# A change to a kernel

A Trainium2 kernel in raw Bass. Each change is traced through the code before it is run; then its result is given, and at the end why.

## The inputs

From the reference program:

~~~python
kernel_name = 'mk_gnn_ffn_d1_gnn_r16_15f1ed'
~~~

The reference program's inputs, by name, type and shape:

~~~text
x: float32 [3125, 256]
src: int32 [50000]
dst: int32 [50000]
L0_gnn_W: float32 [256, 2048]
L0_gnn_att_src: float32 [8, 256]
L0_gnn_att_dst: float32 [8, 256]
L0_gnn_bias: float32 [256]
L0_ffn_router_w: float32 [8, 256]
L0_ffn_w1: float32 [8, 256, 256]
L0_ffn_b1: float32 [8, 256]
L0_ffn_w2: float32 [8, 256, 256]
L0_ffn_b2: float32 [8, 256]
~~~

## The kernel

This version passes the check below. Parts that the changes do not touch are left out, as marked.

~~~python
from contextlib import ExitStack
import concourse.bass as bass
from concourse import mybir
F32 = mybir.dt.float32
I32 = mybir.dt.int32
U8 = mybir.dt.uint8
ALU = mybir.AluOpType
ACT = mybir.ActivationFunctionType
AX_X = mybir.AxisListType.X
PE, POOL, SP = mybir.EngineType.PE, mybir.EngineType.Pool, mybir.EngineType.SP
P = 128
BIG = 1e30
# ... lines 13 to 15 left out
ACT_ROWS = 2
RSQRT_MAGIC = float(0x5F3759DF)
NEWTON_STEPS = 3
EXP_LOW = -87.0
LOG2E = 1.4426950408889634
ROUND = 12582912.0
EXP2_COEF = [1.53533621e-04, 1.33988746e-03, 9.61843736e-03, 5.55033247e-02, 2.40226479e-01, 6.93147203e-01]
CHUNKS = 16
BLK = 128
GROUP_KB = 3
GROUP_PLAN = ((3, 16),) * 7 + ((2, 16), (2, 12))
QUAD = 4
WORDS = 4
HOME = 32
UNIT = 2
SPREAD = 20
OVER = SPREAD - UNIT
SLOTS = HOME + OVER
ACC_RING = 3
SPREAD_RING = 8
# ... lines 36 to 43 stand in the diff
FIRST_JOBS = 21
ACT_WEIGHTS = FIRST_JOBS
LAST_SENDS = {3: (20, 21), 4: (22,), 5: (23,), 6: (24,)}
SPANS_BEHIND = 9
BASE_STORES = ((1, 5), (5, 9), (9, 13), (13, 17), (17, 20))
TN_RING = 10
TN_NEAR = 2
RAW_RING = 3
AGG_RING = 3
EARLY = 2
XS_RING = 18
XS_FIRST = 10
FILLS_AHEAD_OF = XS_RING
Y_RING = 5
CLOSE = Y_RING - 1
def gat_moe_kernel(nc, x, src, dst, W, att_src, att_dst, gnn_bias, router_w, w1, b1, w2, b2, out):
    N, D = x.shape
    E = src.shape[0]
    H, C = att_src.shape
    NX = router_w.shape[0]
    TILES = -(-N // P)
    FULL = N // P
    LAST = N - FULL * P
    NB = -(-E // (BLK * 2 * QUAD)) * 2 * QUAD
# ... lines 68 to 74 left out
    NS = TILES * HOMES
# ... lines 76 to 96 left out
    ROW = D + H
# ... lines 98 to 100 left out
    node_table = nc.dram_tensor("node_table", [TILES * P, ROW], F32).ap()
# ... lines 102 to 118 left out
    with ExitStack() as ctx:
# ... lines 120 to 136 left out
        xT = ring[:, o:o + TILES * D].rearrange("p (t d) -> p t d", d=D)
# ... lines 138 to 185 left out
        home_f, first_f, even_f, slot_f, last_home_f, extra_f, row_f, extra_sum, first_row, last_row = (
# ... lines 187 to 238 left out
        ident = sb("ident", [P, P])
# ... lines 240 to 262 left out
        step_cols = sb("step_cols", [P, 2])
        marks_f = sb("marks_f", [1, NS])
        marks_to = sb("marks_to", [1, NS], I32)
        ones_row = sb("ones_row", [1, P])
        stats = sb("stats", [P, TILES, 6])
        mean = sb("mean", [P, TILES])
        rstd = sb("rstd", [P, TILES])
# ... lines 270 to 274 left out
        x_logits = sb("x_logits", [P, TILES, NX])
        rT_sum = sb("rT_sum", [P, NX])
        bias_cols = sb("bias_cols", [P, 2])
        score_all = sb("score_all", [P, TILES, 2 * H])
# ... lines 279 to 287 left out
        early_last = [score_all.rearrange("p t h -> p (t h)"), tT[1].rearrange("p k n -> p (k n)")]
# ... lines 289 to 352 left out
        banks = ctx.enter_context(nc.psum_tensor("banks", [P, 8, 512], F32))
        bank = [banks[:, j, :] for j in range(8)]
# ... lines 355 to 378 left out
        tables_ready, home_bc_done, step_row_done = sem("tables_ready"), sem("home_bc_done"), sem("step_row_done")
        BASES, BIAS_ROWS, HOME_ROWS, STEP_COLS, STEPS = range(1, 6)
# ... lines 381 to 383 left out
        in_router, logits_kept = sem("in_router"), sem("logits_kept")
        w_turned, wT_ready, w_router_done, w_router_placed = (
            sem("w_turned"), sem("wT_ready"), sem("w_router_done"), sem("w_router_placed"))
        xn_ready, xT_done, xT_ready, score_done, score_ready = (
            sem("xn_ready"), sem("xT_done"), sem("xT_ready"), sem("score_done"), sem("score_ready"))
        xn_by_act, centre_ready = sem("xn_by_act"), sem("centre_ready")
        xn_stored, node_scores_stored, target_scores_stored = (
            sem("xn_stored"), sem("node_scores_stored"), sem("target_scores_stored"))
# ... lines 392 to 442 left out
        PICKS = {t + 1: q for t, q in SHIFTS.items()}
        POSITIONS_AFTER = {t + 1: q for t, q in PICKS.items()}
        PLACES = {t + 1: q for t, q in POSITIONS_AFTER.items()}
        assert max(PLACES) == TILES - 2 and FIRST_TILES + UNROLL in SHIFTS and TILES - 3 not in (*SHIFTS, *PICKS, *PLACES)
        POSITIONS, COUNTS = slice(256, 256 + UNROLL * NX), slice(384, 384 + NX)
        def rows_of(t):
            return TILES - 1 - t
        def slot_of(b):
            return (b + SLOT0) % ROOM
        def kb_of(g):
            return GROUP_PLAN[g][0]
        def chunks_of(g):
            return GROUP_PLAN[g][1]
        def blocks_of(g):
            return chunks_of(g) * kb_of(g)
        def far_by(g):
            return 16 * sum(blocks_of(i) for i in range(g % 2, g + 1, 2))
        def got_of(g):
            return g % 2 if g < GROUPS - 2 else g - GROUPS + 4
# ... lines 462 to 467 stand in the diff
            for a, ends_of in ((1, dst), (0, src)):
                sp.dma_start(edges_i[0:TURN_WHOLE, a, :], ends_of[0:TURN_WHOLE * RUN].rearrange("(i n) -> i n", n=RUN))\
                    .then_inc(in_edges, 16)
            sp.wait_ge(edges_pad, 1)
            for a, ends_of in ((1, dst), (0, src)):
                for i in range(TURN_WHOLE, TURN_ROWS):
                    n = min(RUN, E - i * RUN)
                    sp.dma_start(edges_i[i:i + 1, a, 0:n], ends_of[i * RUN:i * RUN + n].rearrange("(i n) -> i n", i=1))\
                        .then_inc(in_edges, 16)
            sp.dma_start(r_rows, router_w).then_inc(in_router, 16)
            for k in range(2):
                sp.dma_start(W_in[:, k, :], W[k * P:(k + 1) * P, :]).then_inc(in_W[k], 16)
            sp.wait_ge(last_rows_zeroed, 1)
            for i in range(TILES // UNROLL):
                t1 = min(FULL, (i + 1) * UNROLL)
                sp.dma_start(xn[:, i * UNROLL:t1, :],
                             x[i * UNROLL * P:t1 * P, :].rearrange("(t p) d -> p t d", p=P)).then_inc(in_x[i], 16)
            sp.dma_start(xn[0:LAST_WHOLE, FULL, :], x[FULL * P:FULL * P + LAST_WHOLE, :]).then_inc(in_x[-1], 16)
            sp.dma_start(xn[LAST_WHOLE:LAST, FULL, :], x[FULL * P + LAST_WHOLE:N, :]).then_inc(in_x[-1], 16)
# ... lines 487 to 513 left out
                for r in range(QUAD):
                    sp.dma_start(near_hot[r * HOME:(r + 1) * HOME, 0:blocks_of(g) // QUAD, :].bitcast(I32)
                                 .rearrange("p (c k) j -> p c (k j)", k=kb_of(g)),
                                 bass.AP(tensor=dst_table.tensor, offset=at + r * n, ap=[[0, HOME], [QUAD * n, ch // QUAD], [1, n]]))\
                        .then_inc(in_near, 16)
            sp.wait_ge(dst_stored, 16)
            q0 = 0
            for g0, g1 in ((0, WHOLE), (WHOLE, GROUPS)):
                n = kb_of(g0) * BLK
                fours = sum(chunks_of(g) for g in range(g0, g1)) // QUAD
                for k in range(kb_of(g0)):
                    sp.dma_start(first_q[q0 + k:q0 + kb_of(g0) * fours:kb_of(g0), :],
                                 bass.AP(tensor=dst_table.tensor, offset=first_of[g0] * BLK + k * BLK, ap=[[QUAD * n, fours], [n, QUAD]]),
                                 allow_slow_non_contiguous=True).then_inc(first_q_in, 16)
                q0 += kb_of(g0) * fours
            load_scan(0)
            load_near(0)
            load_scan(1)
            for i in range(TILES // UNROLL):
                sp.wait_ge(xn_ready, (i + 1) * (UNROLL - ACT_ROWS))
# ... lines 534 to 545 stand in the diff
            sp.dma_start(stretch_table, bass.AP(tensor=score_table.tensor, offset=UNIT * H, ap=[[UNIT * H, STRETCHES], [1, SPREAD * H]]))\
                .then_inc(target_scores_stored, 16)
            sp.dma_start(bias_bc[:, :], gnn_bias.partition_broadcast(P)).then_inc(in_small, 16)
            for k in range(2):
                sp.dma_start(b1_sb[:, :, k], b1[:, k * P:(k + 1) * P].rearrange("e p -> p e"),
                             allow_slow_non_contiguous=True).then_inc(in_small, 16)
            for g in range(1, GROUPS):
                if g + 1 < GROUPS:
                    load_scan(g + 1)
                load_near(g)
            def load_raw(t):
                j = t % RAW_RING
                for v in range(HOMES):
                    at = t * HOMES + v
                    sp.wait_ge(stage_out[at % ACC_RING], 16 * (at // ACC_RING + 1))
                if t >= RAW_RING:
                    sp.wait_ge(agg_over, t - RAW_RING + 2)
                    if t - RAW_RING >= EARLY:
                        sp.wait_ge(agg_own, t - RAW_RING - EARLY + 1)
                elif t == RAW_RING - 1:
# ... lines 566 to 568 left out
            def load_nodes(i):
                t0, t1 = TILES - (i + 1) * UNROLL, min(FULL, TILES - i * UNROLL)
                sp.dma_start(x_all[:, t0:t1, :], x[t0 * P:t1 * P, :].rearrange("(t p) d -> p t d", p=P))\
# ... lines 572 to 637 left out
        def _(pool):
# ... lines 639 to 644 left out
            link(pool.memset(ident[:, :], 0.0))
            pool.affine_select(out=ident[:, :], in_=ident[:, :], compare_op=ALU.not_equal, fill=1.0, base=0,
# ... lines 647 to 652 left out
            for row in dst_scan:
                link(pool.memset(row[:, :], -1))
# ... lines 655 to 677 left out
            def gather(g, first, last):
                for s in range(first, last):
                    if g >= 2 and s % QUAD == 0:
                        pool.wait_ge(block_done, first_of[g] - ROOM + s + QUAD + 1)
                    b = first_of[g] + s
                    pool.indirect_dma_start(rows[:, slot_of(b), :], None, node_table,
                                            bass.IndirectOffsetOnAxis(idx[:, b:b + 1], 0)).then_inc(got[got_of(g)], 16)
# ... lines 685 to 720 left out
            def add_far_blocks(g):
                    before_g = pool.value_load(far_before[0:1, g:g + 1], min_val=0, max_val=NB)
                    with pool.Fori(0, blocks_of(g) // 2) as s:
                        for j in range(2):
# ... lines 725 to 727 left out
                            pool.tensor_copy(far_rows[:, j, :].unsqueeze(1),
# ... lines 729 to 733 left out
                            with pool.If(more > 0):
                                with pool.Fori(0, more) as d:
                                    n = before + d
                                    pool.wait_ge(extra_done, n + 1)
                                    pool.wait_ge(extra_ready, n + 1)
                                    to = pool.snap((at + d) % NS)
                                    pool.tensor_tensor(extra_rel[:, :], dst_far[:, bass.ds(b, 1)],
                                                       home_at[0:BLK, bass.ds(to, 1)], ALU.subtract)\
                                        .then_inc(extra_rel_ready, 1)
                                    pool.wait_ge(extra_rel_ready, 2 * n + 1)
                                    pool.tensor_tensor(extra_hot[:, 0, :], ids[0:BLK, :],
                                                       extra_rel[:, 0:1].to_broadcast([BLK, HOME]),
                                                       ALU.subtract).then_inc(extra_rel_ready, 1)
                                    pool.wait_ge(extra_rel_ready, 2 * n + 2)
                                    pool.sem_inc(pool_mark, 1)
                                    pool.tensor_single_scalar(extra_hot[:, 0, :], extra_hot[:, 0, :], 0.0,
                                                              op=ALU.is_equal).then_inc(extra_hot_ready, 1)
                                    pool.wait_ge(extra_hot_ready, n + 1)
                                    pool.tensor_tensor(
                                        extra[:, bass.ds(n % 2, 1), :].rearrange("p o (d h) -> p o d h", h=H),
                                        extra_hot[:, :, :].unsqueeze(3).to_broadcast([BLK, 1, HOME, H]),
                                        alpha[:, bass.ds(b, 1), :].unsqueeze(2).to_broadcast([BLK, 1, HOME, H]),
# ... lines 756 to 765 stand in the diff
            for r in range(QUAD):
                pool.indirect_dma_start(stretches[:, r * HOME * H:r * HOME * H + SPREAD * H], None, stretch_table,
                                        bass.IndirectOffsetOnAxis(stretch_idx[:, r:r + 1], 0)).then_inc(stretches_in, 16)
            gather(0, AHEAD_OF_STRETCHES, FIRST_GATHERS)
            pool.wait_ge(w_router_done, 1)
            gather(0, FIRST_GATHERS, GB)
            gather(1, 0, AHEAD_OF_TABLES)
            pool.wait_ge(tables_ready, STEPS)
            first_far_scores()
            gather(1, AHEAD_OF_TABLES, GB)
            for g in range(2, GROUPS):
                far_groups(g - 2)
                gather(g, 0, blocks_of(g))
            far_groups(GROUPS - 2, GROUPS - 1)
            pool.wait_ge(block_done, first_of[GROUPS - 1] + 1)
            pool.memset(x_all[:, FULL, :], 0.0).then_inc(last_rows_zeroed, 1)
            pool.wait_ge(in_small, 16 * 3)
            for t in range(TILES):
                if t % UNROLL == 0:
# ... lines 785 to 790 left out
            def store_base(i):
                t0, t1 = BASE_STORES[i]
                a, b = rows_of(t1 - 1), rows_of(t0) + 1
                pool.wait_ge(base_done, t1)
# ... lines 795 to 847 left out
        def _(pe):
# ... lines 849 to 853 left out
            for a in (1, 0):
                for r in range(TURN_BLOCKS):
                    m = pe.transpose(bank[a][:, r * TURN_ROWS:(r + 1) * TURN_ROWS], edges_f[:, a, r * BLK:(r + 1) * BLK],
                                     ident[0:TURN_ROWS, 0:TURN_ROWS])
            m.then_inc(edgesT_done, 1)
            pe.wait_ge(dst_ready, 1)
            pe.matmul(bank[3][0:1, 0:NB], ident[:, BLK - 1:BLK], dst_far[:, :], start=True, stop=True).then_inc(last_row_done, 1)
            def turn_x(pair):
                if pair >= len(TURNED_BANKS):
                    pe.wait_ge(xT_ready, pair - len(TURNED_BANKS) + 1)
                for t in range(2 * pair, min(TILES, 2 * pair + 2)):
                    i = t // UNROLL
                    pe.wait_ge(in_x[i], 16 * (1 if i < TILES // UNROLL - 1 else 3))
                    for k in range(2):
                        at = t % 2 * D + k * P
                        m = pe.transpose(bank[TURNED_BANKS[pair % len(TURNED_BANKS)]][:, at:at + P], xn[:, t, k * P:(k + 1) * P],
                                         ident[:, :])
                m.then_inc(xT_done, 1)
            def mean_va(a):
                pe.wait_ge(va_summed, a + 1)
                for k in range(2):
                    m = pe.matmul(bank[(1, 3)[a]][:, 0:H], ones_sq[:, :], va_of[a][:, k, :], start=(k == 0), stop=(k == 1))
                m.then_inc(va_mean_done, 1)
# ... lines 877 to 883 stand in the diff
            for pair in range(len(TURNED_BANKS)):
                turn_x(pair)
            pe.wait_ge(dst_ready, 1)
            pe.wait_ge(idx_ready, 1)
            pe.wait_ge(in_router, 16)
            for k in range(2):
                pe.transpose(bank[1][:, H + k * NX:H + (k + 1) * NX], r_rows[:, k * P:(k + 1) * P], ident[0:NX, 0:NX])
            mean_va(0)
            for pair in range(len(TURNED_BANKS), 2 * len(TURNED_BANKS)):
                turn_x(pair)
            pe.wait_ge(va_ready, 1)
            for pair in range(pairs):
                if pair + 2 * len(TURNED_BANKS) < pairs:
                    turn_x(pair + 2 * len(TURNED_BANKS))
# ... lines 898 to 904 stand in the diff
                m = score(1, t)
            m.then_inc(score_done, 1)
# ... lines 907 to 917 stand in the diff
                if i >= 2:
                    pe.wait_ge(wT_ready, i - 1)
                for n in range(4):
                    k, c = divmod(4 * i + n, W_PARTS // 2)
                    m = pe.transpose(bank[(0, 2)[i % 2]][:, n * P:(n + 1) * P], W_in[:, k, c * P:(c + 1) * P], ident[:, :])
                m.then_inc(w_turned, 1)
            for i in range(W_PARTS // 2):
                pe.wait_ge(wT_ready, i // 2 + 1)
                for f in range(2):
                    pe.matmul(bank[7][:, i * NX:(i + 1) * NX], wT[:, 2 * i + f, :], rT[:, f, :], start=(f == 0), stop=(f == 1))
            pe.wait_ge(tables_ready, BIAS_ROWS)
# ... lines 929 to 944 stand in the diff
                for k in range(2):
                    m = pe.matmul(columns[:, k, bass.ds(at * (UNIT * H), SPREAD * H)], lhs[:, k * P:(k + 1) * P], weights,
                                  start=False, stop=True, skip_group_check=True)
                return m
            def near_scores(g, quad, kb, chunks):
                pe.wait_ge(near_hot_ready, g + 1)
                for c in range(chunks // QUAD):
                    for k in range(kb):
                        at = k * BLK + c * QUAD * H
                        m = pe.matmul(turn_bank[:, at:at + QUAD * H], near_hot[:, c * kb + k, :],
                                      near[:, bass.ds(quad + (c * kb + k), 1), :], start=True, stop=True)
                m.then_inc(near_done, 1)
            def turn_scores(g, kb):
                pe.wait_ge(e_ready, g + 1)
                for k in range(kb):
                    m = pe.transpose(turn_bank[:, k * BLK:(k + 1) * BLK], edge_e[:, k, :], ident[:, :])
                m.then_inc(eT_done, 1)
            def gather_pieces(g, chunks):
                pe.wait_ge(pieces_ready, g + 1)
# ... lines 964 to 969 left out
            def turn_alpha(g, kb, chunks):
                pe.wait_ge(alpha_scan, g + 1)
                to = alpha_bank[:, 0:chunks * kb * H].rearrange("p (c k h) -> p k c h", k=kb, h=H)
                for k in range(kb):
                    m = pe.transpose(to[:, k, :, :], buf_X[0:H * chunks, k * BLK:(k + 1) * BLK], ident[0:H * chunks, 0:H * chunks])
                m.then_inc(alphaT_done, 1)
            def group(g, quad, slot, ring, size, nxt, steps):
# ... lines 977 to 989 left out
                with pe.If(is_far < 1):
                    for q in range(size // QUAD):
                        if q % WORDS == 0:
                            n = min(WORDS, size // QUAD - q)
                            word_of, homes_of = (
                                nc.values_load_multi_w_load_instructions(row[0:1, bass.ds(quad + q, n)], engines=[PE], min_val=0,
                                                                         max_val=2 ** 31 - 1, skip_runtime_bounds_check_because="any word may stand there")[1]
                                for row in (words, home_words))
# ... lines 998 to 1075 left out
            def positions(q):
                pe.wait_ge(taken_ready, q + 1)
                t1 = (q + 1) * UNROLL
                if t1 in (FIRST_TILES, TILES):
                    pe.matmul(bank[7][:, COUNTS], ones_sq[:, :], taken[:, t1, :], start=True, stop=True)
                    pe.matmul(bank[6][:, 0:t1 * NX], ones_sq[:, :], taken[:, 0:t1, :].rearrange("p t e -> p (t e)"), start=True, stop=True)
                pe.matmul(bank[7][:, POSITIONS], before_me[:, :], pick_tmp[:, :, :], start=True, stop=False)
                pe.matmul(bank[7][:, POSITIONS], ones_sq[:, :], taken[:, q * UNROLL:t1, :],
                          start=False, stop=True).then_inc(pos_done, 1)
            def turn_tiles(n):
                pe.wait_ge(tiles_counted, n + 1)
                for i in range(2):
                    m = pe.matmul(bank[6][0:1, 256 + 64 * i:256 + 64 * i + len(ROUND_JOBS[n])], tile_of[:, i:i + 1],
                                  ident[:, 0:len(ROUND_JOBS[n])], start=True, stop=True)
                m.then_inc(tiles_turned, 1)
            def turn_xs(j):
# ... lines 1092 to 1096 left out
                for k in range(2):
                    m = pe.transpose(xsT_bank[j % 2][:, k * P:(k + 1) * P], xs[j % XS_RING][:, k * P:(k + 1) * P], ident[:, :])
# ... lines 1099 to 1150 left out
        def _(act):
# ... lines 1152 to 1154 left out
            act.copy(stretches, zeros[0:QUADS, 0:1].to_broadcast([QUADS, QUAD * HOME * H])).then_inc(zero_ready, 1)
# ... lines 1156 to 1158 left out
            act.copy(near.rearrange("p m c -> p (m c)"), zeros[:, 0:1].to_broadcast([P, NB * H])).then_inc(zero_ready, 1)
            for pair in range((TILES + 1) // 2):
                t0, t1 = 2 * pair, min(TILES, 2 * pair + 2)
                act.wait_ge(xT_done, pair + 1)
                act.copy(xT[:, t0:t1, :].rearrange("p t d -> p (t d)"),
                         bank[TURNED_BANKS[pair % len(TURNED_BANKS)]][:, 0:(t1 - t0) * D]).then_inc(xT_ready, 1)
            act.wait_ge(centre_ready, 1)
            for t in range(TILES):
                if t % UNROLL >= UNROLL - ACT_ROWS:
                    act.activation(xn[:, t, :], xn[:, t, :], ACT.Identity, bias=inv_tmp[:, t:t + 1], scale=rstd[:, t:t + 1])\
# ... lines 1169 to 1174 left out
            for r in range(QUAD):
                lanes = slice(r * HOME, (r + 1) * HOME)
                for n, j in enumerate((3, 1)):
# ... lines 1178 to 1181 left out
            act.wait_ge(tables_ready, STEPS)
            for r in range(ACC_RING):
                act.copy(bank[r], zeros[:, 0:1].to_broadcast([P, 512]))
                act.copy(bank[r + 4], zeros[:, 0:1].to_broadcast([P, 512])).then_inc(acc_free, 1)
# ... lines 1186 to 1189 left out
            for v in range(NS):
# ... lines 1191 to 1203 left out
                act.copy(views[0], zeros[:, 0:1].to_broadcast([P, SLOTS * H]))
                act.wait_ge(drained, 2 * v + 2)
                act.copy(views[1], zeros[:, 0:1].to_broadcast([P, SLOTS * H])).then_inc(acc_free, 1)
                act.dma_start(agg_table[v], stage[j]).then_inc(stage_out[j], 16)
            act.wait_ge(in_small, 16 * 3)
            def own_part(t):
# ... lines 1210 to 1215 left out
                to = aggt[t % AGG_RING].rearrange("p (k h) (v n) -> p k h v n", k=2, n=HOME)[:, :, :, ::-1, ::-1]
                for k in range(2):
                    a = act.copy(to[:, k, :, :, OVER:HOME],
                                 raw[t % RAW_RING][:, :, k, OVER:HOME, :].rearrange("p v n h -> p h v n"))
                a.then_inc(agg_own, 1)
            def rows_to_send(t):
# ... lines 1222 to 1224 left out
                act.activation(tn[t % TN_RING][:, 0:D], x_all[:, rows_of(t), :], ACT.Identity, bias=half[:, t:t + 1],
                               scale=rstd[:, t:t + 1]).then_inc(tn_ready, 1)
# ... lines 1227 to 1295 left out
        def _(dve):
# ... lines 1297 to 1308 left out
                    chained(dve.tensor_tensor(t, t, half_v, ALU.mult))
                    chained(dve.scalar_tensor_tensor(y, t, 1.5, y, ALU.add, ALU.mult))
            def exp(to, x, scaled, u, n, r, q):
                link(dve.tensor_scalar(scaled, x, LOG2E, EXP_LOW * LOG2E, ALU.mult, ALU.max))
                link(dve.tensor_scalar(n, scaled, ROUND, ROUND, ALU.add, ALU.subtract))
                link(dve.tensor_tensor(r, scaled, n, ALU.subtract))
                link(dve.tensor_scalar(u.bitcast(I32), n, 127.0, 2.0 ** 23, ALU.add, ALU.mult))
                link(dve.tensor_scalar(q, r, EXP2_COEF[0], None, ALU.mult))
                for c in EXP2_COEF[1:]:
                    link(dve.scalar_tensor_tensor(q, q, c, r, ALU.add, ALU.mult))
                link(dve.scalar_tensor_tensor(to, q, 1.0, u, ALU.add, ALU.mult))
            dve.memset(edges_end, N).then_inc(edges_pad, 1)
            dve.memset(zeros[:, :], 0.0).then_inc(zeros_ready, 1)
            link(dve.memset(ones_row[:, :], 1.0))
            dve.wait_ge(in_edges, 16 * 2 * (1 + TURN_ROWS - TURN_WHOLE))
            link(dve.tensor_scalar(edges_f[:, 1, :], edges_i[:, 1, ::-1], -1.0, float(MIRROR), ALU.mult, ALU.add))
            dve.tensor_copy(edges_f[:, 0, :], edges_i[:, 0, ::-1]).then_inc(edges_ready, 1)
            dve.tensor_copy(dst_keys, edges_f[:, 1, :]).then_inc(keys_ready, 1)
            dve.wait_ge(edgesT_done, 1)
            dve.tensor_copy(dst_far[:, :].rearrange("p (i r) -> p r i", r=TURN_BLOCKS),
# ... lines 1329 to 1341 stand in the diff
                some = va_of[a]
                if a == 0:
# ... lines 1344 to 1357 stand in the diff
            dve.wait_ge(in_W[1], 16)
            sum_va(0, 1)
            dve.wait_ge(dst_ready, 1)
            link(dve.tensor_copy(first_i[:, :], dst_far[0:1, :]))
            dve.wait_ge(last_row_done, 1)
            link(dve.tensor_copy(last_i[:, :], bank[3][0:1, 0:NB]))
            for t in range(TILES):
                if t % UNROLL == 0:
                    i = t // UNROLL
                    dve.wait_ge(in_x[i], 16 * (1 if i < TILES // UNROLL - 1 else 3))
                if t == UNROLL:
                    center_va(0)
                dve.bn_stats(stats[:, t, :], xn[:, t, :]).then_inc(dve_chain, 1)
            count[0] += TILES
            dve.wait_ge(dve_chain, count[0])
            link(dve.tensor_tensor(mean[:, :], stats[:, :, 1], stats[:, :, 4], ALU.add))
            link(dve.tensor_scalar(mean[:, :], mean[:, :], 0.5, None, ALU.mult))
            link(dve.tensor_tensor(half[:, :], stats[:, :, 1], stats[:, :, 4], ALU.subtract))
            link(dve.tensor_scalar(half[:, :], half[:, :], 0.5, None, ALU.mult))
            link(dve.tensor_tensor(half[:, :], half[:, :], half[:, :], ALU.mult))
            link(dve.tensor_tensor(rstd[:, :], stats[:, :, 2], stats[:, :, 5], ALU.add))
            link(dve.scalar_tensor_tensor(rstd[:, :], rstd[:, :], 1.0 / D, half[:, :], ALU.mult, ALU.add))
            inv_sqrt(link, rstd[:, :], rstd[:, :], half[:, :], inv_tmp[:, :])
# ... lines 1381 to 1392 stand in the diff
            dve.wait_ge(consts_ready, 4)
            link(dve.tensor_single_scalar(lane_i[:, :], node_ids_i[:, 0:1], HOME - 1, op=ALU.bitwise_and))
            link(dve.tensor_scalar(lane[:, :], lane_i[:, :], -1.0, SPREAD - 1.0, ALU.mult, ALU.add))
            link(dve.tensor_single_scalar(stretch_idx[:, :], first_q[:, :], -UNIT, op=ALU.bitwise_and))
            link(dve.tensor_copy(base_wide, stretch_idx[:, :].unsqueeze(2).to_broadcast([QUADS, QUAD, HOME])))
# ... lines 1398 to 1404 stand in the diff
            dve.sem_inc(tables_ready, 1)
            dve.wait_ge(base_bc_done, 1)
            link(dve.tensor_scalar(near_key[:, :], bank[7][:, 0:QUADS], lane[:, 0:1], None, ALU.add))
            def near_hots(g):
                n = blocks_of(g) // QUAD
                q0 = first_of[g] // QUAD
                dve.wait_ge(in_near, 16 * QUAD * (g + 1))
                dve.tensor_tensor(near_hot[:, 0:n, :], near_hot[:, 0:n, :].bitcast(I32),
                                  near_key[:, q0:q0 + n].unsqueeze(2).to_broadcast([P, n, BLK]), ALU.is_equal).then_inc(near_hot_ready, 1)
            link(dve.tensor_copy(ids_row, ids[:, 0:SPREAD]))
            near_hots(0)
            link(dve.tensor_single_scalar(home[:, :], first_i[:, :], 5, op=ALU.arith_shift_right))
            link(dve.tensor_copy(home_f[:, :], home[:, :]))
            link(dve.tensor_scalar(row_tmp[:, :], home[:, :], 43691.0, None, ALU.mult))
            link(dve.tensor_single_scalar(row_tmp[:, :], row_tmp[:, :], 17, op=ALU.arith_shift_right))
            link(dve.tensor_copy(slot_f[:, :], row_tmp[:, :]))
            link(dve.scalar_tensor_tensor(slot_f[:, :], slot_f[:, :], -float(ACC_RING), home_f[:, :], ALU.mult, ALU.add))
            link(dve.tensor_single_scalar(row_tmp[:, :], first_i[:, :], HOME - 1, op=ALU.bitwise_and))
            link(dve.tensor_copy(first_f[:, :], row_tmp[:, :]))
            link(dve.tensor_single_scalar(row_tmp[:, :], row_tmp[:, :], 1, op=ALU.arith_shift_right))
            link(dve.tensor_copy(even_f[:, :], row_tmp[:, :]))
            link(dve.scalar_tensor_tensor(even_f[:, :], slot_f[:, :], float(BANK), even_f[:, :], ALU.mult, ALU.add))
            link(dve.tensor_copy(place, even_f[:, :]))
            link(dve.tensor_copy(places[:, :], even_f[:, :]))
# ... lines 1429 to 1431 left out
            link(dve.tensor_copy(last_home_f[:, :], row_tmp[:, :]))
            link(dve.tensor_single_scalar(row_tmp[:, :], first_i[:, :], -UNIT, op=ALU.bitwise_and))
            link(dve.tensor_copy(even_f[:, :], row_tmp[:, :]))
            link(dve.tensor_copy(extra_f[:, :], last_i[:, :]))
            link(dve.tensor_tensor(extra_f[:, :], extra_f[:, :], even_f[:, :], ALU.subtract))
            link(dve.tensor_scalar(extra_f[:, :], extra_f[:, :], float(SPREAD), None, ALU.is_ge))
            link(dve.tensor_tensor(last_home_f[:, :], last_home_f[:, :], home_f[:, :], ALU.subtract))
            link(dve.scalar_tensor_tensor(extra_f[:, :], last_home_f[:, :], 1.0, extra_f[:, :], ALU.add, ALU.mult))
            link(dve.scalar_tensor_tensor(last_home_f[:, :], extra_f[:, :], -1.0, home_f[:, :], ALU.add, ALU.add))
            dve.sem_inc(tables_ready, 1)
# ... lines 1442 to 1445 left out
            homes_q = home_f[:, :].rearrange("p (g b) -> p g b", b=QUAD)
# ... lines 1447 to 1449 left out
            for n, row, per in ((0, span_f, QUAD), (1, extra_f, 1)):
                for g0, g1 in alike:
                    link(dve.tensor_reduce(far_f[:, n, g0:g1], row[:, first_of[g0] // per:first_of[g1] // per]
# ... lines 1453 to 1455 left out
            link(dve.tensor_scalar(far_f[:, 0, :], far_f[:, 1, 0:1].to_broadcast([1, GROUPS]), 1.0, None, ALU.min))
# ... lines 1457 to 1465 left out
            for to, row in ((b_home, home_f), (b_slot, slot_f), (b_first, first_f)):
                for some, of in at_bounds:
                    link(dve.tensor_copy(to[:, some], row[:, of]))
# ... lines 1469 to 1492 left out
            dve.wait_ge(home_bc_done, 1)
# ... lines 1494 to 1501 left out
            link(dve.tensor_reduce(step_cols[:, 0:1], reach_junk, AX_X, ALU.add))
            link(dve.scalar_tensor_tensor(reach_junk, last_home_bc, home_ids, first_home_bc, ALU.min, ALU.subtract))
            link(dve.tensor_scalar(reach_junk, reach_junk, 1.0, 0.0, ALU.add, ALU.max))
            link(dve.tensor_reduce(step_cols[:, 1:2], reach_junk, AX_X, ALU.add))
            link(dve.tensor_scalar(step_cols[:, 0:1], step_cols[:, 0:1], 1.0, None, ALU.add))
            link(dve.tensor_scalar(step_cols[:, 1:2], step_cols[:, 1:2], 2.0, None, ALU.add))
            dve.sem_inc(tables_ready, 1)
            dve.wait_ge(step_row_done, 1)
# ... lines 1510 to 1512 left out
            dve.tensor_copy(marks_to[:, :], marks_f[:, :]).then_inc(tables_ready, 1)
            link(dve.tensor_reduce(chunk_sel[:, :], ident[:, :].rearrange("p (c h) -> p c h", h=H), AX_X, ALU.add))
            link(dve.tensor_reduce(head_sel[:, :], ident[:, :].rearrange("p (c h) -> p h c", h=H), AX_X, ALU.add))
            link(dve.tensor_copy(head_selT[:, :].rearrange("p (c h) -> p c h", h=H),
                                 ident[0:H, 0:H].unsqueeze(1).to_broadcast([H, CHUNKS, H])))
# ... lines 1518 to 1524 left out
            link(dve.tensor_tensor(x_logits[:, :, :], x_logits[:, :, :],
                                   bank[7][:, sums_at:sums_at + H].unsqueeze(1).to_broadcast([P, TILES, NX]), ALU.add))
# ... lines 1527 to 1532 left out
            def flags(g):
# ... lines 1534 to 1542 left out
                unread = ids_row[:, 0:1].to_broadcast([P, n - 1])
# ... lines 1544 to 1548 left out
                link(dve.tensor_tensor(hot[:, 0:blocks_of(g), :],
                                       ids_row.unsqueeze(1).to_broadcast([BLK, blocks_of(g), SPREAD]),
                                       dst_rel[:, first_of[g]:first_of[g + 1]].unsqueeze(2)
                                       .to_broadcast([BLK, blocks_of(g), SPREAD]), ALU.is_equal))
            def scores(g):
# ... lines 1554 to 1560 left out
                to, near_by = (v.rearrange("p (k c h) -> p c k h", c=CHUNKS, h=H)
                               for v in (edge_e.rearrange("p k n -> p (k n)")[:, 0:kb * P], turn_bank[:, 0:kb * P]))
                for s0, s1 in ((0, whole), (whole, here), (here, min(nb, cut)), (cut, nb)):
                    if s0 < s1:
# ... lines 1565 to 1570 left out
                        link(dve.tensor_tensor(part(to), some, part(near_by), ALU.add))
# ... lines 1572 to 1574 left out
            def local_softmax(g):
# ... lines 1576 to 1591 left out
                dve.tensor_tensor(piece_in[:, :, :], chunk_sel[:, :].unsqueeze(1).to_broadcast([P, 6, CHUNKS]),
                                  ends[:, :].unsqueeze(2).to_broadcast([P, 6, CHUNKS]), ALU.mult).then_inc(pieces_ready, 1)
# ... lines 1594 to 1601 left out
            def join_pieces(g):
# ... lines 1603 to 1621 left out
                dve.tensor_scalar(fac_diag[:, :], ident[0:H, 0:H], piece_f[:, 0:1], None, ALU.mult).then_inc(fac_ready, 1)
            def weigh(g):
# ... lines 1624 to 1628 left out
                link(dve.tensor_tensor(piece_out[:, :, :], got_back, chunk_sel[:, :].unsqueeze(1).to_broadcast([P, 2, CHUNKS]),
# ... lines 1630 to 1637 left out
            def bound(g):
                at = dve.value_load(bound_home[0:1, g - 1:g], min_val=0, max_val=NS - 1)
                return at, [dve.value_load(row[0:1, g - 1:g], min_val=0, max_val=ACC_RING * 512 - H)
                            for row in (bound_main, bound_over)]
# ... lines 1642 to 1654 left out
            def spreads(g):
                keep, first_mask, last_mask, hot, ends, inner = masks(g)
                for q in range(blocks_of(g) // QUAD):
# ... lines 1658 to 1661 left out
                    dve.tensor_tensor(
                        spread[:, s:s + QUAD, :].rearrange("p s (d h) -> p s d h", h=H),
                        hot[:, q * QUAD:(q + 1) * QUAD, :].unsqueeze(3).to_broadcast([BLK, QUAD, SPREAD, H]),
                        alphas_in_bank(g)[:, q * QUAD:(q + 1) * QUAD, :].unsqueeze(2).to_broadcast([BLK, QUAD, SPREAD, H]),
# ... lines 1666 to 1686 left out
            def over_part(t):
# ... lines 1688 to 1696 left out
                to = aggt[t % AGG_RING].rearrange("p (k h) (v n) -> p k h v n", k=2, n=HOME)[:, :, :, ::-1, ::-1]
                if t < EARLY:
                    for k in range(2):
                        dve.tensor_copy(to[:, k, :, :, OVER:HOME],
                                        raw[j][:, :, k, OVER:HOME, :].rearrange("p v n h -> p h v n"))
                for k in range(2):
                    if t:
                        dve.tensor_tensor(to[:, k, :, 0, 0:OVER], raw[j][:, 0, k, 0:OVER, :].rearrange("p n h -> p h n"),
                                          raw[(t - 1) % RAW_RING][:, HOMES - 1, k, HOME:SLOTS, :].rearrange("p n h -> p h n"),
                                          ALU.add)
                    else:
                        dve.tensor_copy(to[:, k, :, 0, 0:OVER], raw[j][:, 0, k, 0:OVER, :].rearrange("p n h -> p h n"))
                    a = dve.tensor_tensor(to[:, k, :, 1:HOMES, 0:OVER],
# ... lines 1710 to 1712 left out
            def bc(v, tiles):
                return v.unsqueeze(2).to_broadcast([P, tiles, NX])
            def add_node(t):
                dve.wait_ge(bias_added, t + 1)
                dve.wait_ge(proj_done, t + 1)
                link(dve.scalar_tensor_tensor(x_logits[:, rows_of(t), :], bank[proj_bank(t)][:, D:CN], 1.0 / H, x_logits[:, rows_of(t), :],
# ... lines 1719 to 1723 left out
            def normalise(t0, tiles):
                a = slice(t0, t0 + tiles)
# ... lines 1726 to 1730 left out
                link(dve.tensor_tensor(rstd[:, a], stats[:, a, 2], stats[:, a, 5], ALU.add))
                link(dve.scalar_tensor_tensor(rstd[:, a], rstd[:, a], 1.0 / D, half[:, a], ALU.mult, ALU.add))
                inv_sqrt(link, rstd[:, a], rstd[:, a], half[:, a], inv_tmp[:, a])
                link(dve.scalar_tensor_tensor(half[:, a], mean[:, a], -1.0, rstd[:, a], ALU.mult, ALU.mult))
                dve.tensor_scalar(inv_tmp[:, a], rstd[:, a], 1.0, None, ALU.add).then_inc(norms_ready, 1)
                dve.wait_ge(norms_ready, [stop for _, stop in NORMS].index(t0 + tiles) + 1)
            def parts(q):
                tiles = slice(q * UNROLL, (q + 1) * UNROLL)
                r = [row5[:, n, :] for n in range(8)]
                return tiles, r, rev_ids[:, :].unsqueeze(1).to_broadcast([P, UNROLL, NX])
            def shift_logits(q):
                tiles, r, rev = parts(q)
                scores = probs[:, :, :]
                link(dve.tensor_tensor(scores, bc(mean[:, tiles], UNROLL), rT_sum[:, :].unsqueeze(1).to_broadcast([P, UNROLL, NX]), ALU.mult))
                link(dve.tensor_tensor(scores, x_logits[:, TILES - tiles.stop:TILES - tiles.start, :][:, ::-1, :], scores, ALU.subtract))
                link(dve.tensor_tensor(scores, scores, bc(rstd[:, tiles], UNROLL), ALU.mult))
# ... lines 1747 to 1823 left out
            def job_lists(n):
                cols, room, wide, ids_of, (lists, at, tmp) = job_parts(n)
                ends_of = list_ends[:, :].unsqueeze(1).to_broadcast(wide)
                link(dve.tensor_tensor(room, ids_of.unsqueeze(2).to_broadcast(wide), ends_of, ALU.is_ge))
# ... lines 1828 to 1832 left out
            def job_rows(n):
                cols, room, wide, ids_of, (lists, at, tmp) = job_parts(n)
                if n:
                    link(dve.tensor_tensor(room, job_rev[:, cols].unsqueeze(2).to_broadcast(wide),
                                           rev_ids[:, :].unsqueeze(1).to_broadcast(wide), ALU.is_equal))
                    link(dve.tensor_tensor(room, room, first_lists[:, :].unsqueeze(1).to_broadcast(wide), ALU.mult))
# ... lines 1839 to 1849 left out
            def job_tiles(n):
# ... lines 1851 to 1853 left out
                link(dve.tensor_tensor(own_row[:, 0:jobs], rows_at, ident[:, 0:jobs], ALU.mult))
# ... lines 1855 to 1859 left out
            def waits(n):
# ... lines 1861 to 1866 left out
                def wide(v):
                    return v.unsqueeze(2).to_broadcast([1, jobs, CLOSE])
                dve.wait_ge(tiles_turned, n + 1)
                turned = bank[6][0:1, 256:384].rearrange("p (i j) -> p i j", i=2)[:, :, 0:jobs]
                link(dve.scalar_tensor_tensor(spans[:, 0:2, CLOSE:CLOSE + jobs], lists.unsqueeze(1).to_broadcast([1, 2, jobs]),
# ... lines 1872 to 1923 left out
            def normalise_five(t):
                for t0, t1 in NORMS:
                    if t + 1 == t1 and t1 - t0 == UNROLL:
                        normalise(t0, UNROLL)
# ... lines 1928 to 2000 left out
~~~

## The check

Each version is built for the chip and then run in the instruction-level simulator with its race detector on. The run must end, and the outputs must be finite and agree with the reference within bounds. A version can fail by a data race, a semaphore race, a deadlock, NaN or inf, wrong values, a read of memory that it has not written, or a refusal by the build. The simulator fills memory that was never written with NaN and refuses most reads of bytes that still belong to an earlier tile.

## Change 1, to the kernel above

~~~diff
--- before.py
+++ after.py
@@ -36,8 +36,10 @@
 TURN_BLOCKS = 4
 TURNED_BANKS = (2, 4, 5, 6)
 AHEAD_OF_STRETCHES = 28
+SCORES_FIRST = 16
+AHEAD_OF_VECTORS = 23
 AHEAD_OF_TABLES = 12
-FIRST_GATHERS = 32
+FIRST_GATHERS = 40
 UNROLL = 5
 NORMS = ((0, 5), (5, 10), (10, 15), (15, 20), (20, 23), (23, 25))
 FIRST_TILES = 15
@@ -462,6 +464,9 @@
         def got_by(g):
             return 16 * sum(blocks_of(i) for i in range(g + 1) if got_of(i) == got_of(g))
         FIRST_LOADS = kb_of(0) + kb_of(WHOLE)
+        SCORE_PARTS = ((0, SCORES_FIRST), (SCORES_FIRST, TILES))
+        def score_bank(a, t):
+            return 1 if a else 7 if t >= SCORES_FIRST else 0
         block = ctx.enter_context(nc.Block())
         @block.sync
         def _(sp):
@@ -534,12 +539,13 @@
                 sp.wait_ge(xn_by_act, (i + 1) * ACT_ROWS)
                 sp.dma_start(node_table[:, 0:D].rearrange("(t p) d -> p t d", p=P)[:, i * UNROLL:(i + 1) * UNROLL, :],
                              xn[:, i * UNROLL:(i + 1) * UNROLL, :]).then_inc(xn_stored, 16)
-            sp.wait_ge(score_ready, 1)
-            sp.dma_start(node_table[:, D:].rearrange("(t p) h -> p t h", p=P), score_all[:, :, 0:H])\
-                .then_inc(node_scores_stored, 16)
+            for i, (t0, t1) in enumerate(SCORE_PARTS):
+                sp.wait_ge(score_ready, i + 1)
+                sp.dma_start(node_table[:, D:].rearrange("(t p) h -> p t h", p=P)[:, t0:t1, :], score_all[:, t0:t1, 0:H])\
+                    .then_inc(node_scores_stored, 16)
             sp.dma_start(bias_cols[:, :], gnn_bias.rearrange("(k p) -> p k", p=P), allow_slow_non_contiguous=True)\
                 .then_inc(in_router, 16)
-            sp.wait_ge(score_ready, 2)
+            sp.wait_ge(score_ready, len(SCORE_PARTS) + 1)
             sp.dma_start(score_table[SPREAD:SPREAD + TILES * P, :].rearrange("(t p) h -> p t h", p=P), score_all[:, :, H:2 * H])\
                 .then_inc(target_scores_stored, 16)
             sp.wait_ge(target_scores_stored, 16 * 3)
@@ -756,10 +762,11 @@
                                         ALU.mult).then_inc(extra_ready, 1)
             pool.sem_inc(extra_ready, 1)
             pool.wait_ge(idx_ready, 1)
-            pool.wait_ge(node_scores_stored, 16)
+            pool.wait_ge(node_scores_stored, 16 * len(SCORE_PARTS))
             pool.wait_ge(xn_stored, 16 * (TILES // UNROLL))
+            gather(0, 0, AHEAD_OF_VECTORS)
             pool.wait_ge(va_summed, 2)
-            gather(0, 0, AHEAD_OF_STRETCHES)
+            gather(0, AHEAD_OF_VECTORS, AHEAD_OF_STRETCHES)
             pool.wait_ge(target_scores_stored, 16 * 4)
             pool.wait_ge(tables_ready, BASES)
             pool.wait_ge(zero_ready, 1)
@@ -877,7 +884,7 @@
             def score(a, t):
                 n = (H + NX, H)[a]
                 for k in range(2):
-                    m = pe.matmul(bank[a][:, t * n:(t + 1) * n], xT[:, t, k * P:(k + 1) * P],
+                    m = pe.matmul(bank[score_bank(a, t)][:, t * n:(t + 1) * n], xT[:, t, k * P:(k + 1) * P],
                                   va[:, k, 0:H + NX] if a == 0 else va_of[1][:, k, :], start=(k == 0), stop=(k == 1))
                 return m
             pairs = (TILES + 1) // 2
@@ -898,7 +905,8 @@
                 pe.wait_ge(xT_ready, pair + 1)
                 for t in range(2 * pair, min(TILES, 2 * pair + 2)):
                     m = score(0, t)
-            m.then_inc(score_done, 1)
+                    if t + 1 in (SCORES_FIRST, TILES):
+                        m.then_inc(score_done, 1)
             mean_va(1)
             pe.wait_ge(va_ready, 2)
             for t in range(TILES):
@@ -907,11 +915,7 @@
             pe.wait_ge(tables_ready, BASES)
             pe.matmul(bank[7][:, 0:QUADS], base_wide.rearrange("p r j -> p (r j)"), ident[0:QUADS, 0:QUADS],
                       start=True, stop=True).then_inc(base_bc_done, 1)
-            pe.wait_ge(tables_ready, HOME_ROWS)
-            for to, row in ((4, even_f), (5, home_f), (6, last_home_f)):
-                m = pe.matmul(bank[to][:, 0:NB], ones_row[0:1, :], row[0:1, :], start=True, stop=True)
-            m.then_inc(home_bc_done, 1)
-            pe.wait_ge(logits_kept, 1)
+            pe.wait_ge(logits_kept, len(SCORE_PARTS))
             pe.wait_ge(near_hot_ready, 1)
             W_PARTS = 2 * H * C // P
             for i in range(W_PARTS // 4):
@@ -929,16 +933,20 @@
             for k in range(2):
                 m = pe.matmul(bank[7][:, 2 * H * NX:2 * H * NX + H + NX], ones_sq[:, :], va[:, k, 0:H + NX], start=(k == 0), stop=(k == 1))
             m.then_inc(w_router_done, 1)
-            pe.wait_ge(tables_ready, STEP_COLS)
-            for c in range(2):
-                m = pe.transpose(bank[2][0:1, c * P:(c + 1) * P], step_cols[:, c:c + 1], ident[:, :])
-            m.then_inc(step_row_done, 1)
+            pe.wait_ge(tables_ready, HOME_ROWS)
+            for to, row in ((4, even_f), (5, home_f), (6, last_home_f)):
+                m = pe.matmul(bank[to][:, 0:NB], ones_row[0:1, :], row[0:1, :], start=True, stop=True)
+            m.then_inc(home_bc_done, 1)
             pe.wait_ge(stretches_in, 16 * QUAD)
             for h in range(H):
                 to = bank[(3, 1)[h // (H // 2)]]
                 at = h % (H // 2) * QUADS
                 m = pe.transpose(to[:, at:at + QUADS], stretches.rearrange("p (n h) -> p h n", h=H)[:, h, :], ident[0:QUADS, 0:QUADS])
             m.then_inc(stretches_turned, 1)
+            pe.wait_ge(tables_ready, STEP_COLS)
+            for c in range(2):
+                m = pe.transpose(bank[2][0:1, c * P:(c + 1) * P], step_cols[:, c:c + 1], ident[:, :])
+            m.then_inc(step_row_done, 1)
             words = places[0:1, :].bitcast(I32)
             home_words = homes[0:1, :].bitcast(I32)
             def add_block(at, lhs, weights):
@@ -1329,13 +1337,13 @@
                             bank[1][:, 0:NB].rearrange("p (r i) -> p r i", r=TURN_BLOCKS)[:, :, ::-1]).then_inc(dst_ready, 1)
             dve.tensor_copy(idx[:, :].rearrange("p (i r) -> p r i", r=TURN_BLOCKS),
                             bank[0][:, 0:NB].rearrange("p (r i) -> p r i", r=TURN_BLOCKS)[:, :, ::-1]).then_inc(idx_ready, 1)
-            def sum_va(a, k):
-                for h in range(H):
+            def sum_va(a, k, heads=range(H)):
+                for h in heads:
                     link(dve.tensor_tensor_reduce(out=junk[:, 0:C], in0=W_in[:, k, h * C:(h + 1) * C],
                                                   in1=att_bc[:, a, h * C:(h + 1) * C], scale=1.0, scalar=0.0,
                                                   op0=ALU.mult, op1=ALU.add,
                                                   accum_out=va_of[a][:, k, h:h + 1]))
-                if k:
+                if k and H - 1 in heads:
                     dve.sem_inc(va_summed, 1)
             def center_va(a):
                 dve.wait_ge(va_mean_done, a + 1)
@@ -1344,14 +1352,13 @@
                     link(dve.tensor_copy(rT, bank[1][:, H:H + 2 * NX].rearrange("p (k e) -> p k e", k=2)))
                 dve.scalar_tensor_tensor(some, bank[(1, 3)[a]][:, 0:H].unsqueeze(1).to_broadcast([P, 2, H]), -1.0 / D, some,
                                          ALU.mult, ALU.add).then_inc(va_ready, 1)
-            def scale_scores(a):
-                dve.wait_ge(score_done, a + 1)
+            def scale_scores(a, t0, t1):
                 n = (H + NX, H)[a]
-                got_scores = bank[a][:, 0:TILES * n].rearrange("p (t h) -> p t h", h=n)
-                dve.tensor_tensor(score_all[:, :, a * H:(a + 1) * H], got_scores[:, :, 0:H],
-                                  rstd[:, :].unsqueeze(2).to_broadcast([P, TILES, H]), ALU.mult).then_inc(score_ready, 1)
+                got_scores = bank[score_bank(a, t0)][:, t0 * n:t1 * n].rearrange("p (t h) -> p t h", h=n)
+                dve.tensor_tensor(score_all[:, t0:t1, a * H:(a + 1) * H], got_scores[:, :, 0:H],
+                                  rstd[:, t0:t1].unsqueeze(2).to_broadcast([P, t1 - t0, H]), ALU.mult).then_inc(score_ready, 1)
                 if a == 0:
-                    dve.tensor_copy(x_logits[:, :, :], got_scores[:, :, H:]).then_inc(logits_kept, 1)
+                    dve.tensor_copy(x_logits[:, t0:t1, :], got_scores[:, :, H:]).then_inc(logits_kept, 1)
             dve.wait_ge(in_att[0], 16)
             dve.wait_ge(in_W[0], 16)
             sum_va(0, 0)
@@ -1381,12 +1388,17 @@
             dve.wait_ge(xT_done, (TILES + 1) // 2)
             dve.scalar_tensor_tensor(inv_tmp[:, :], mean[:, :], -1.0, rstd[:, :], ALU.mult, ALU.mult).then_inc(centre_ready, 1)
             for t in range(TILES):
+                if t == SCORES_FIRST:
+                    dve.wait_ge(score_done, 1)
+                    scale_scores(0, *SCORE_PARTS[0])
                 if t % UNROLL < UNROLL - ACT_ROWS:
                     dve.tensor_scalar(xn[:, t, :], xn[:, t, :], mean[:, t:t + 1], rstd[:, t:t + 1],
                                       ALU.subtract, ALU.mult).then_inc(xn_ready, 1)
             dve.wait_ge(in_att[1], 16)
-            sum_va(1, 0)
-            scale_scores(0)
+            sum_va(1, 0, range(H // 2))
+            dve.wait_ge(score_done, 2)
+            scale_scores(0, *SCORE_PARTS[1])
+            sum_va(1, 0, range(H // 2, H))
             sum_va(1, 1)
             center_va(1)
             dve.wait_ge(first_q_in, 16 * FIRST_LOADS)
@@ -1398,7 +1410,8 @@
             link(dve.tensor_single_scalar(stretch_idx[:, :], first_q[:, :], 1, op=ALU.arith_shift_right))
             link(dve.tensor_scalar(stretch_idx[:, :], stretch_idx[:, :], -1.0, STRETCHES - 1.0, ALU.mult, ALU.add))
             dve.sem_inc(tables_ready, 1)
-            scale_scores(1)
+            dve.wait_ge(score_done, 3)
+            scale_scores(1, 0, TILES)
             dve.wait_ge(in_router, 16 * 2)
             for k in range(2):
                 link(dve.tensor_scalar(va[:, k, 0:H], rT[:, k, :], bias_cols[:, k:k + 1], None, ALU.mult))
~~~

### Trace

1. Hunks in order.
- Constants: `SCORES_FIRST = 16`, `AHEAD_OF_VECTORS = 23`, `FIRST_GATHERS` 32 to 40.
- Helpers: `SCORE_PARTS = ((0,16),(16,TILES))`; `score_bank` gives bank 1 for a=1, bank 0 for t<16, bank 7 for t>=16.
- SP: node scores stored in two DMAs; waits on `score_ready` 1, 2, then 3.
- Pool: waits `node_scores_stored` 32; blocks 0..22 of `rows` gathered before `va_summed` 2.
- PE `score`: bank choice; `score_done` incremented at t=15 and t=24.
- PE: `logits_kept` wait becomes 2; the home broadcast (banks 4, 5, 6) moves behind `w_router_done`; the step transposes (bank 2) move behind the stretches (banks 3, 1).
- DVE `sum_va`: a head range, guarded increment. DVE `scale_scores`: tile range, wait moved to the callers.
- DVE: first part scaled inside the `xn` loop at t=16; second part between halves of `sum_va(1, 0)`; `score_done` 3 before a=1.

2. Sizes. `NORMS` ends at 25, so TILES=25. `chunk_sel` splits 128 columns into 16 chunks of H, so H=8. Adding `bank[7][:, sums_at:sums_at + H]` broadcast to `[P, TILES, NX]` gives NX=8. For a=0, n=16: t=0 takes bank 0 columns 0:16, t=15 takes 240:256, t=16 takes bank 7 columns 256:272, t=24 takes 384:400. All fit in 512. For a=1, n=8, bank 1 columns 0:200, as before. The reader uses `score_bank(a, t0)` and `t0 * n:t1 * n`: (0,16) reads bank 0 0:256, (16,25) reads bank 7 256:400, and a=1 reads bank 1 0:200. Writer and reader agree; views `[P, 9, 8]` match the `rstd` slice.

3. Does reading bank 0 collide with continuing scores? DVE reads it after `score_done` 1, which t=15's last matmul raises; matmuls complete in program order by the Trainium skill (TensorE page). PE then writes bank 7 only, and `turn_x` uses banks 2, 4, 5, 6. Bank 7 is read after `score_done` 2; PE is then at `mean_va(1)`, which waits `va_summed` 2 and writes bank 3. No collision.

4. Who next writes bank 7? The base matmul, columns 0:QUADS, before the `logits_kept` wait. Its gate is `tables_ready` BASES. On DVE that increment follows both reads of bank 7, then linked `sum_va` instructions, `center_va(1)` and further linked work. DVE is a strict FIFO, and the linked work has completed before `sem_inc`. Bank 7's scores have therefore been read out. `start=True` there clears bits, not data, and nothing accumulates on the old scores. Bank 0 is reused by the W transposes only after `logits_kept` 2.

5. Semaphore counts. `score_done`: 1 (t=15), 2 (t=24), 3 (a=1, t=24); waits 1, 2, 3. `score_ready`: 1, 2, 3 from three `scale_scores` calls; SP waits 1, 2, 3. `logits_kept`: 1, 2; PE waits 2. `node_scores_stored`: two DMAs of 16, wait 32, the full total, so partial completions of one cannot stand in for the other. The two writes are disjoint tile rows of `node_table`. `va_summed`: `sum_va(0,1)` gives 1; both halves with k=0 give nothing; `sum_va(1,1)` has the default range containing 7 and gives 2.

6. Can DVE hang at t=16 in the `xn` loop? `score_done` 1 needs pairs 0..7 of PE. PE needs `va_ready` 1, raised by `center_va(0)` inside the earlier `bn_stats` loop, and `xT_ready` 8, raised by ACT copies gated by `xT_done` only. DVE had already waited `xT_done` 13, reached by `turn_x(12)` in pair 4. No PE step up to t=15 needs the remaining `xn` writes, and ACT's rows need only `centre_ready`, raised earlier. SP's `xn_ready` waits come later in time but block nothing here. For part two, score t=24 needs pair 12, again ACT copies only.

7. Does the split `sum_va` break data? Heads 0..3, then 4..7 of `va_of[1][:, 0, :]`; each `accum_out` is its own column, all before `center_va(1)`. `scale_scores` writes `score_all` columns 0:8 for its tiles and `x_logits`; neither is read by `sum_va`. `rstd` was completed by linked instructions before the loop.

8. PE reorder: cycle? DVE's printed order is BASES, `scale_scores(1)`, a BIAS_ROWS increment, `base_bc_done`, `near_hots(0)`, HOME_ROWS, `home_bc_done`, STEP_COLS, `step_row_done`. PE now: base, `near_hot_ready` 1, W turns with `wT_ready`, BIAS_ROWS, router sums, HOME_ROWS, home broadcast, `stretches_in`, STEP_COLS, step transposes. `near_hot_ready` 1 precedes HOME_ROWS on DVE, so that part closes. The writer of `wT_ready` is left out; a printed DVE writer behind `home_bc_done` would close a cycle, but none is printed.
`stretches_in` 64 needs Pool past `target_scores_stored` 64, which needs `score_ready` 3, early on DVE, and BASES and `zero_ready`. No printed wait there needs `step_row_done`. ACT's `tables_ready` STEPS wait stands behind its stretch copies, whose feed no longer waits for the steps. No cycle shows.

9. Banks in the reorder. Home broadcast: banks 4, 5, 6 last held x transposes, read before `xT_ready`. Stretches: banks 3 and 1; `center_va(1)` and `scale_scores(1)` precede `target_scores_stored`, hence `stretches_in`. Step transposes: bank 2 last held a W turn; the router loop waits `wT_ready` up to 15 // 2 + 1 = 8, all turns with W_PARTS=32. ACT reading banks 3, 1 meets PE in bank 2 only, a different bank.

10. Early gathers. Does writing `rows` slots for blocks 0..22 before `va_summed` 2 overwrite something still read? Indices and table rows are ready: `idx_ready`, `node_scores_stored` 32, `xn_stored` remain waited. At that point DVE may still read `W_in` and `att_bc[1]` and write `junk`; PE still reads `xT`. The old code let blocks 0..27 run beside score(1) and the W turns, so `xT` and `W_in` are not named as dangers by that wait; `att_bc` or `junk` could be. The ring layout and `SLOT0` are left out. A region of 25 tiles x 256 floats, as `xn` is, is 24.2 slots of 264, so 23 fits a count of whole slots in it, but this is not proof.

11. `FIRST_GATHERS` 40: blocks 32..39 now run before `w_router_done`. They still follow `va_summed` 2, BASES and `target_scores_stored` 64, so `att_bc` and `xT` are finished. `W_in` or `wT` under those slots would race; the layout is left out. Nothing printed places them there. `got` totals are unchanged, since (0,23), (23,28), (28,40), (40,GB) cover each block once.

12. Weighing: every printed access is ordered. The riskiest access in the printed text, PE's base write into bank 7 after scores were placed there, is closed by `pe.wait_ge(tables_ready, BASES)` behind both DVE reads. What remains is aliasing of gather slots under unseen layout, which would be a data race. The forecast is that the version passes.

Verdict before the run: it passes the check (chance of passing: 76 in 100).

### Result

The version passed the check. It also gave the right result on a Trainium2 chip.

## Why change 1 passed

A near version failed with a data race:

~~~text
PsumBankConflict: PSUM bank conflict (core 0): DVE READ(banks) and the earlier PE WRITE(banks) both use PSUM bank 0, partitions 0-31, and nothing orders them: the earlier instruction is PE instruction #104 and engine DVE is only synchronized with PE instructions through #95.
Prior Instruction I-8648 :  PE Matmult wait:S[xT_ready]>=11 out=[dt.float32@banks_set+320:[[4096, 128], [1, 16]]] in=[dt.float32@va_set:[[48, 128], [1, 16]], dt.float32@ring_set+19968:[[25472, 128], [1, 128]]] start_tensor_calc=True stop_tensor_calc=False tile_size=(128, 128) tile_position=(0, 0) 
[cut]
~~~

From that version to this one:

~~~diff
--- before.py
+++ after.py
@@ -466,4 +466,6 @@
         FIRST_LOADS = kb_of(0) + kb_of(WHOLE)
         SCORE_PARTS = ((0, SCORES_FIRST), (SCORES_FIRST, TILES))
+        def score_bank(a, t):
+            return 1 if a else 7 if t >= SCORES_FIRST else 0
         block = ctx.enter_context(nc.Block())
         @block.sync
@@ -883,5 +885,5 @@
                 n = (H + NX, H)[a]
                 for k in range(2):
-                    m = pe.matmul(bank[a][:, t * n:(t + 1) * n], xT[:, t, k * P:(k + 1) * P],
+                    m = pe.matmul(bank[score_bank(a, t)][:, t * n:(t + 1) * n], xT[:, t, k * P:(k + 1) * P],
                                   va[:, k, 0:H + NX] if a == 0 else va_of[1][:, k, :], start=(k == 0), stop=(k == 1))
                 return m
@@ -914,5 +916,5 @@
             pe.matmul(bank[7][:, 0:QUADS], base_wide.rearrange("p r j -> p (r j)"), ident[0:QUADS, 0:QUADS],
                       start=True, stop=True).then_inc(base_bc_done, 1)
-            pe.wait_ge(logits_kept, 1)
+            pe.wait_ge(logits_kept, len(SCORE_PARTS))
             pe.wait_ge(near_hot_ready, 1)
             W_PARTS = 2 * H * C // P
@@ -1353,9 +1355,9 @@
             def scale_scores(a, t0, t1):
                 n = (H + NX, H)[a]
-                got_scores = bank[a][:, 0:TILES * n].rearrange("p (t h) -> p t h", h=n)
-                dve.tensor_tensor(score_all[:, t0:t1, a * H:(a + 1) * H], got_scores[:, t0:t1, 0:H],
+                got_scores = bank[score_bank(a, t0)][:, t0 * n:t1 * n].rearrange("p (t h) -> p t h", h=n)
+                dve.tensor_tensor(score_all[:, t0:t1, a * H:(a + 1) * H], got_scores[:, :, 0:H],
                                   rstd[:, t0:t1].unsqueeze(2).to_broadcast([P, t1 - t0, H]), ALU.mult).then_inc(score_ready, 1)
-                if a == 0 and t1 == TILES:
-                    dve.tensor_copy(x_logits[:, :, :], got_scores[:, :, H:]).then_inc(logits_kept, 1)
+                if a == 0:
+                    dve.tensor_copy(x_logits[:, t0:t1, :], got_scores[:, :, H:]).then_inc(logits_kept, 1)
             dve.wait_ge(in_att[0], 16)
             dve.wait_ge(in_W[0], 16)
~~~

The easiest place to break was the early read of the first sixteen tiles' scores. `dve.wait_ge(score_done, 1)` lets DVE read while PE goes on with tiles 16 to 24. `score_bank` keeps the two apart: for a=0, tiles 0 to 15 fill bank 0 columns 0:256 and tiles 16 to 24 fill bank 7 columns 256:400.

The near version wrote `bank[a]` for every tile, so the later scores stayed in bank 0. Its message names a PE Matmult into bank 0 at offset 320, sixteen columns wide: tile 20 at n=16, waiting `xT_ready` 11, which is pair 10. DVE was synchronized with PE only through #95, the matmul is #104, and nothing ordered it against the read. The DVE instruction is not printed; it is likely the `tensor_tensor` of the first part. Disjoint columns do not help: the PSUM page makes the collision one of bank and quadrant.

Three lines complete the split. `x_logits` is now copied per part, since each part lies in its own bank. The base matmul into bank 7 stands behind `pe.wait_ge(tables_ready, BASES)`, which DVE raises after both reads. `pe.wait_ge(logits_kept, len(SCORE_PARTS))` guards the later reuse of bank 0 and the router writes to bank 7.

The trace in hindsight. The forecast was right. Steps 2 and 3 decided it: bank 0 columns 0:256 against bank 7 columns 256:400, with PE's later scores and x turns away from bank 0. Step 4 closed the bank 7 reuse.

Step 9's "ACT reading banks 3, 1 meets PE in bank 2 only" is not shown false, but it rests on left-out lines: the body of ACT's loop `for n, j in enumerate((3, 1)):` is not printed, nor is all of PE's later group work. In the printed code the W turns and router sums stand before the stretch transposes in PE's queue, and the step transposes that follow them write bank 2.

Steps 8, 10 and 11 rested on left-out lines: the writer of `wT_ready`, the ring layout and `SLOT0`. The pass settles that no deadlock occurs and that the simulator found no race from blocks 0 to 22 or 32 to 39.

To carry over. When a change lets one engine read part of a PSUM result while PE still writes the rest, check that the two parts lie in different banks or different quadrants, not merely different columns, then check every later reuse of the new bank against the last read.
